# A change to a kernel

A Trainium2 kernel in Tile for eight cores. Each change is traced through the code before it is run; then its result is given, and at the end why.

## The inputs

From the reference program:

~~~python
kernel_name = 'mk_seq_postln_d1_jaxref_r2_a32420'
~~~

The reference program's inputs, by name, type and shape, before any split over the cores:

~~~text
L0_attn_x: bfloat16 [1, 8192, 512]
L0_attn_W_in: bfloat16 [512, 1536]
L0_attn_b_in: bfloat16 [1536]
L0_attn_short_w: bfloat16 [1536, 3]
L0_attn_short_b: bfloat16 [1536]
L0_attn_W1: bfloat16 [3, 64]
L0_attn_b1: bfloat16 [64]
L0_attn_f1: bfloat16 [64]
L0_attn_W2: bfloat16 [64, 64]
L0_attn_b2: bfloat16 [64]
L0_attn_f2: bfloat16 [64]
L0_attn_W3: bfloat16 [64, 512]
L0_attn_b3: bfloat16 [512]
L0_attn_filter_bias: bfloat16 [512]
L0_attn_W_out: bfloat16 [512, 512]
L0_attn_b_out: bfloat16 [512]
L0_ffn_controller: bfloat16 [512, 32, 4]
L0_ffn_f1: bfloat16 [512, 32, 4, 32]
L0_ffn_bias: bfloat16 [32, 4, 32]
L0_ffn_f2: bfloat16 [32, 4, 32, 512]
~~~

## The kernel

This version passes the check below. Parts that the changes do not touch are left out, as marked.

~~~python
import math
import numpy as np
import ml_dtypes
from concourse import mybir
import concourse.bass as bass
from concourse.libnrt import PhysicalAddress, logical_to_physical_core_id
from concourse.kernels.custom_comms.operand import get_peer_info
L = 8192
N = 2 * L
D = 512
G8 = [list(range(8))]
BF = mybir.dt.bfloat16
F32 = mybir.dt.float32
ACT = mybir.ActivationFunctionType
ALU = mybir.AluOpType
# ... lines 16 to 21 stand in the diff
    dv002V dv000A pw5 st6 dv003V dv001A wo6 bn4 ap5 di01 bn6 pw4 tr5 dv012A st7 tv5V dv013A wo7 dv011V
    pw6 dv010A ap4 in01 bn7 ap6 pw7 tr4 iv01 in00 tv4A ap7 eo07 iv00 eo04 ev07A eo05 eo06 ev04V ev05A
    eo02 sh07S eo00 ev06V ev02A eo01 sh04P sh05S lg2 ev00A ev01V sh02P sh06S eo03 mx2 sh00P tr2 sh01S
    ev03A tr3 eq2 tr6 tv2A tv3V tr7 sh03S tv6V mt2 tv7A lg1 pm2V di20 mx1 lg3 dv202A dv203V dv201A eq1
# ... lines 26 to 41 left out
def _bf(a):
    return np.ascontiguousarray(a).astype(ml_dtypes.bfloat16)
def _constants():
    n1 = np.arange(64)[:, None]
    k1 = np.arange(64)[None]
    f1 = np.exp(-2j * np.pi * n1 * (k1 + 0.5) / 128)
    F1 = _bf(np.concatenate([f1.real, f1.imag], axis=1))
    n2 = np.arange(128)[:, None, None]
    kk = np.arange(64)[None, :, None]
    k2 = np.arange(128)[None, None]
    g = np.exp(-2j * np.pi * ((n2 * (2 * kk + 1 + 256 * k2)) % (2 * N)) / (2 * N))
    G = _bf(np.stack([g.real, g.imag], axis=2).reshape(128, 64 * 256))
    a = np.arange(128)
    f = np.exp(2j * np.pi * ((a[:, None] * a[None]) % 128) / 128)
    F = _bf(np.concatenate([f.real, f.imag], axis=1))
    k = np.arange(64)[:, None, None]
# ... lines 58 to 64 stand in the diff
    phase = (np.float32(0.0001) * ang).astype(np.float32)
    c = np.cos(phase).astype(np.float32)
    s = (-np.sin(phase)).astype(np.float32)
    def split(v, n):
        out = []
        r = v.astype(np.float32)
        for _ in range(n):
            h = r.astype(ml_dtypes.bfloat16)
            out.append(h)
            r = r - h.astype(np.float32)
        return out
    pe = np.stack(split(t, 3) + split(c, 3) + split(s, 3))
    PE = np.ascontiguousarray(pe.reshape(9, 8, 1024).transpose(1, 0, 2))
    pc = np.zeros((8, 128, 16), np.float32)
# ... lines 79 to 85 left out
    DL = np.ascontiguousarray(np.broadcast_to(deltas, (128, D)))
    tie = np.linspace(0.0, 1e-6, 32).astype(np.float32)
    TIE = np.zeros((128, 32), ml_dtypes.bfloat16)
    for n, part in enumerate(split(tie, 3)):
        TIE[n] = part
    ident = np.eye(128)
    bd = (np.arange(128)[:, None] // 32 == (np.arange(64)[None] // 16)).astype(np.float32)
    F1p = np.concatenate([F1, np.zeros((64, 128), F1.dtype)], axis=0)
    CB = np.concatenate([_bf(ident), _bf(bd), F1p, F, TIE], axis=1)
    CF = DL
    return dict(CB=CB, CF=CF, G=G, H=H, PE=PE, PC=pc)
def kernel(tc, ins, outs):
    nc = tc.nc
    out = outs[0]
    cn = {k: nc.inline_tensor(v, "hyc_" + k) for k, v in _constants().items()}
    i = ins
    x = i["L0_attn_x"]
# ... lines 103 to 109 stand in the diff
    ):
        cur = [0]
        def at(shape, dt, name, off):
            return mp.tile(shape, dt, name=name, offset=int(off))
        def persist(shape, dt, name):
            sz = int(np.prod(shape[1:])) * mybir.dt.size(dt)
            t = at(shape, dt, name, cur[0])
            cur[0] += (sz + 31) // 32 * 32
            return t
        def ps(shape, dt=F32):
            return pp.tile(shape, dt, name="ps", tag="ps")
        pid = nc.sync.partition_id()
        CB = persist([128, 608], BF, "CB")
        ident = CB[:, 0:128]
        bdmask = CB[:, 128:192]
        F1 = CB[0:64, 192:320]
        Fc = CB[:, 320:576]
        tie = CB[:, 576:608]
        CF = persist([128, 512], F32, "CF")
        DL = CF[:, 0:512]
        PC = persist([128, 16], F32, "PC")
        W1e = persist([9, 64], BF, "W1e")
        W2b = persist([64, 64], BF, "W2b")
        W2f = persist([64, 64], F32, "W2f")
        hv = persist([64, 4], BF, "hv")
        hvf = persist([64, 4], F32, "hvf")
        rowA = persist([24, 128], BF, "rowA")
        rowW = persist([12, 384], BF, "rowW")
# ... lines 138 to 143 stand in the diff
        allone = persist([128, 128], BF, "allone")
        row0 = persist([128, 128], BF, "row0")
        boB = persist([128, 512], BF, "boB")
# ... lines 147 to 152 stand in the diff
        rX = cur[0]
        xT = persist([128, 4, 1152], BF, "xT")
        cur[0] = (cur[0] + 1023) // 1024 * 1024
        def region(kb):
            o = cur[0]
            cur[0] += int(kb * KB)
            return o
        rF = region(32.25)
        rG = region(32)
# ... lines 162 to 170 stand in the diff
        kt = at([128, 8, 512], BF, "kt", rZ + 16 * KB)
        vx = at([128, 8, 512], BF, "vx", rZ + 24 * KB)
        pe = at([9, 1024], BF, "pe", rA + 16 * KB)
        W3e = at([65, 512], BF, "W3e", rA + 18 * KB)
        h2 = at([65, 1024], BF, "h2", rA + 20 * KB)
        xh = at([2, 512], BF, "xh", rA + 22 * KB)
        Wst = at([128, 4, 512], BF, "Wst", rS)
        ld = nc.sync.dma_start
        ld2 = nc.scalar.dma_start
        ld3 = nc.gpsimd.dma_start
        W1 = i["L0_attn_W1"]
        Wv = i["L0_attn_W_in"]
        xv = x[0, bass.ds(pid * 1024, 1024), :].rearrange(
# ... lines 184 to 190 stand in the diff
                h, q = hq // 2, hq % 2
                ld(out=xres[:, 4 * h + 2 * q + a, :], in_=xv[h, q, a])
                if a == 0 and hq == 0:
# ... lines 194 to 200 stand in the diff
            if k == 0:
                ld2(out=W2b[:], in_=i["L0_attn_W2"][:, :])
        def hvec(c, nme):
# ... lines 204 to 206 left out
        def chrows(v, r0):
            ld3(out=rowA[r0 + 4 : r0 + 12, :], in_=v[512:1536].rearrange("(m p) -> m p", p=128))
            ld3(out=rowA[r0 : r0 + 4, :], in_=v[0:512].rearrange("(r k j) -> k r j", r=8, k=4, j=16))
        chrows(i["L0_attn_b_in"], 0)
        chrows(i["L0_attn_short_b"], 12)
        sw = i["L0_attn_short_w"]
        ld3(out=rowW[4:12, :], in_=sw[512:1536, :].rearrange("(m p) a -> m (p a)", p=128))
# ... lines 214 to 220 stand in the diff
        for c in range(4):
            ld(out=G[:, 16 * c : 16 * c + 16, :], in_=cn["G"][:, 4096 * c : 4096 * c + 4096].rearrange("p (k c) -> p k c", c=256))
        ld(out=boB[:], in_=i["L0_attn_b_out"][:].rearrange("(o d) -> o d", o=1).broadcast_to([128, 512]))
# ... lines 224 to 338 stand in the diff
            nc.vector.tensor_tensor(t[0][:], t[0][:], t[1][:], op=ALU.add)
            nc.vector.tensor_tensor(t[2][:], t[2][:], cb[:, 4:12].unsqueeze(2).broadcast_to([128, 8, 4]), op=ALU.add)
# ... lines 341 to 414 stand in the diff
                nc.tensor.matmul(p[:], lhsT=dg0[:, 3 * m + a, :], rhs=uT0[:, h, m, :, a : a + 64], start=a == 0, stop=a == 2)
            return p
        def x0_evac(h, m, p, eng):
            dst = x0s[:, h, :, m, :].rearrange("p q (b i) -> p q b i", i=32)
            src = p[:].rearrange("p (b q i) -> p q b i", q=2, i=32)
            if eng == "A":
# ... lines 421 to 566 stand in the diff
            x0_evac(1, m, bank.pop(("cv", m)), eng)
        def ga(u):
            h, q = u // 2, u % 2
            nc.vector.tensor_tensor(yg[h][:, q], yin[h][:, 4 * q : 4 * q + 4, :], x0s[:, h, q], op=ALU.mult)
        def st(T):
            p = bank["x1", T] = ps([128, 512])
            nc.tensor.matmul(p[:], lhsT=ident, rhs=xres[:, T, :], start=True, stop=False)
            nc.tensor.matmul(p[:], lhsT=row0[:], rhs=boB[:], start=False, stop=False)
        def wo(T):
            h, q, a = T // 4, T // 2 % 2, T % 2
            for k in range(4):
                nc.tensor.matmul(
                    bank["x1", T][:],
                    lhsT=yg[h][:, q, k, 128 * a : 128 * a + 128],
# ... lines 581 to 711 left out
        def se(u):
            for arm in tc.SwitchCoreId([mybir.EngineType.Pool], n=256):
                rank = arm.logical % 8
                if rank:
                    pnc, rid, mask = route_to(arm, 0)
                    for T in (2 * u, 2 * u + 1):
                        cc.remote_dma(
                            gdr[T][rank],
                            og[:, T, :],
                            remote_sem=cc.sems[T],
                            pid=pnc,
# ... lines 723 to 725 left out
        def so(T):
            ov = out[0, :, :].rearrange("(r a t h q i) d -> h q a r t i d", r=8, a=2, t=4, h=2, q=2, i=32)
            h, q, a = T // 4, T // 2 % 2, T % 2
            for arm in tc.SwitchCoreId([mybir.EngineType.Pool, mybir.EngineType.SP], n=256):
                if arm.logical % 8:
                    continue
                cc.wait_entry_barrier(synchronizes=[gdr[T][:]])
                inc = sum(bin(route_to(arm, 0, r)[2]).count("1") for r in range(1, 8))
# ... lines 734 to 759 stand in the diff
    tc.add_manual_dep(inst.ins, other.ins.name, info, reason="order of issue")
def route_to(arm, to, frm=None):
    base = arm.logical - arm.logical % 8
# ... lines 763 to 765 left out
    src = arm.pa if frm is None else addr(frm)
    p = get_peer_info(src, addr(to))
    return p.peer_pid, p.peer_routing_id, p.peer_dma_mask
~~~

## The check

Each version is built for the chip and then run in the instruction-level simulator with its race detector on. The run must end, and the outputs must be finite and agree with the reference within bounds. A version can fail by a data race, a semaphore race, a deadlock, NaN or inf, wrong values, a read of memory that it has not written, or a refusal by the build. The simulator fills memory that was never written with NaN and refuses most reads of bytes that still belong to an earlier tile. Tile gives a tile its slot at its first write; tiles of one tag take their slots in the order in which the code first writes them, while other ready work may be reordered; a deadlock over slots is found when the kernel is built. The race detector takes semaphore waits and drains, with what follows from them, as order. Queue order serves between TensorE's matmuls and transposes, except in the row-tile case below; on another engine it does not order a compute instruction's write after an earlier compute instruction's read, whatever the distance. It also counts as data races, when nothing orders them, two engines on one PSUM bank and 32-partition quadrant, reads included; two matmuls from different row tiles of one tiling mode into one bank and quadrant; and two Pool instructions in which different Q7 cores both read or both write the same 16 partitions, the cores being counted from each operand's start partition. A wait on an engine's compute instruction covers its earlier compute instructions. Most reads of SBUF or PSUM bytes last written under another tensor's name are refused, padding included.

## Change 1, to the kernel above

~~~diff
--- before.py
+++ after.py
@@ -16,6 +16,32 @@
 AX = mybir.AxisListType
 MAGIC = 12582912.0
 ORDER = (
+    """
+    xt0 kd xe0V xt2 xe2V xt4 xe4V xt6 xe6V hp he vc um50 ve um30 kv xt3 dg3 ka1 ut30 dg2 xt5 ka0 kz01V um20 ut50
+    xe5V ua30 um40 kr01 ut20 ub30P um60 kz00V ks01 um70 wx1 ut40 ua50 xt1 wx0 um10 kr00 kn01 xe1V ua40 um00 ut70
+    ub50P ua20 kb1 wx2 ks00 ut10 ua70 ub20P dg0 kn00 xt7 ua10 ub70P xe7V kz11V ub10P ut60 kb0 xe3V kr11 dg1 wx3 ut00
+    ua60 um71 ub40P ks11 kz10A ua00 ue kn11 ub60P kr10 ut71 um31 ub00V uf ed0P ed1P ko7 gt00P um61 ut31 ks10 ua71
+    ko4 gt30P ko5 kn10 kt7 um11 ut61 kt4 ub71P ko0 kt5 ko3 ko2 ut11 kt0 ko6 gt20P ko1 kt2 um21 kt1 gt10P um41 ua11
+    ut21 kt6 um01 ub11P kt3 ut41 vt0 ua21 vt1 ek vt2 vw0V ut01 xu011 ub21P ua41 xu021 vw2V xv011A um51 ub41P ua31
+    vw1A ua01 xv021A xu001 ub31P ut51 ua61 xu031 xu101 ub01V ub61P xv031V xv001A xu030 xv101A gt01V ha01 ua51 xv030A
+    gt31P ha07 ha04 hb01A gt21V ha00 ub51V ha03 hb04A ha05 xg3P hb07V ha02 hb03A gt11P ha15 hb05V hb02A ha06 ha17
+    hb15A hb06V ha11 vt5 hb17A vt6 hb00V vt4 vw5A vt3 vw6V vt7 vw4A hn01 ha10 vw7V vw3A ha14 hc07 hn00 hb10A hb14V
+    ex hc05 hb11A hd07V hc01 hd05A hc06 hd01A hc02 hd06A hc00 hd02A hc03 hd00A ha13 hd03A ha16 hb13V hc04 hb16A ha12
+    hd04A ja04 wl hb12V ja06 jb04A ja00 ja05 jb06V jb00A ja03 ja01 hn11 jb05A ja02 jb01V ja07 jb03A hc15 jb07V jb02A
+    hc14 hd15A hn10 hc17 jn00 hd14A hc12 jn01 hd17A jc00 hd12V jc02 jd00A jc01 jd02A jc03 jd01A jc04 jd03A jp001V
+    jp000P hc10 jp010V ja16 hd10A ja13 jp011V hc16 hc13 hd16A jz01V jy01P jc05 jz00V hd13A jy00V hc11 jq00A jq01V
+    jd05V jd04A jc07 jb16A jb13V jc06 jp021P jd07A ja11 hd11V ja17 jd06A ja15 jb11V ja12 jb17A ja10 jp031V jb12A
+    ja14
+    """,
+    """
+    xu100 jp030P jb15A jb10V xu111 jb14A jp020V xu020 xv111A jn10 xu000 xv100A jn11 xv020A jz02P jc10 jy02V xv000A
+    jz03V jc11 jy03V jq03A xg0V xg2P jc12 jq02V jd10A jd11V jc13 jd12A la02 jp100V jp101P jd13A la05 lb02A jp111V
+    la07 lb05A jp110V la04 lb07A jc14 jy11V jz11P lb04A jz10V jc15 jy10V jq10A jc17 jd15A jd14V jc16 jd17A jq11V
+    la00 jp120V jp121P fl0 jd16A la03 lb00A jp130V fl1 la01 lb03A jp131V la06 lb01A xu131 jz13V jy13P lb06A jz12V
+    xu110 jq13A jy12V xv131A xu010 jq12V xv110A la11 xv010A la12 lb11A xg1P la16 lb12A la13 lb16A la17 lb13A la15
+    lb17A la10 lb15A la14 lb10A xu120 lb14A xu121 xv120A ma01 xv121A ma00 mb01A ma03 mb00V ma02 mb03A ma10 mb02V
+    ma13 mb10A ey0 ma12 mb13V ma11 mb12A cw3 mb11V cw2 cx3A ey1 cw1 cx2A cw0 cx1A xu130 cx0A xv130V
+    """,
     """
     cv1 ga1 ga0 st1 cve1A st0 wo0 wo1 bn0 st3 bn1 pw0 wo3 ap0 pw1 cv2 bn3 ap1 tr0 cve2V cv0 pw3 tv0A tr1
     cve0A cv3 tv1V ap3 lg0 cve3V st2 mx0 wo2 ga2 eq0 ga3 st4 bn2 mt0 st5 pm0A wo5 pw2 di00 bn5 wo4 ap2
@@ -58,7 +84,7 @@
     t1 = np.arange(128)[None, :, None]
     t2 = np.arange(64)[None, None]
     th = 2 * np.pi * (((t1 + 128 * t2) * (2 * k + 1)) % (2 * N)) / (2 * N)
-    H = _bf(np.stack([2.0 / N * np.cos(th), -2.0 / N * np.sin(th)], axis=1).reshape(128, 128 * 64))
+    H = _bf(np.stack([2.0 / N * np.cos(th), -2.0 / N * np.sin(th)], axis=0).reshape(128, 128 * 64))
     j = (L - 1 - np.arange(L)).astype(np.float32)
     t = (j / np.float32(L - 1)).astype(np.float32)
     ang = (np.float32(2.0 * math.pi) * j / np.float32(L)).astype(np.float32)
@@ -103,7 +129,6 @@
     KB = 1024
     with (
         tc.sbuf_pool(name="main", bufs=1) as mp,
-        tc.sbuf_pool(name="tmp", bufs=2) as tp,
         tc.sbuf_pool(name="small", bufs=4) as sp,
         tc.psum_pool(name="ps", bufs=8) as pp,
         tc.tile_pool(name="dr", bufs=1, space=bass.MemoryType.DRAM) as dp,
@@ -138,6 +163,7 @@
         vec = persist([128, 60], F32, "vec")
         cb = persist([128, 12], F32, "cb")
         edge = persist([128, 2, 12], F32, "edge")
+        ends = [persist([128, 8, 4], F32, "ends%d" % a) for a in range(3)]
         fbias = persist([128, 1], BF, "fbias")
         fbiasf = persist([128, 1], F32, "fbiasf")
         half = persist([128, 1], F32, "half")
@@ -147,6 +173,7 @@
         fb = persist([128, 128], BF, "fb")
         ctrl = persist([128, 4, 128], BF, "ctrl")
         xres = persist([128, 8, 512], BF, "xres")
+        rWO = cur[0]
         WO = persist([128, 4, 512], BF, "WO")
         dg0 = persist([128, 12, 128], BF, "dg0")
         Wx0 = persist([128, 4, 4, 128], BF, "Wx0")
@@ -162,9 +189,11 @@
         rK = region(16)
         rZ = region(32)
         rA = region(24)
-        rS = region(17)
+        rS = region(16)
+        rT = region(12)
         Wvx = at([128, 4, 1024], BF, "Wvx", rF)
-        uc = [at([128, 4, 1024], BF, "uc%d" % s, rF + 16.25 * KB + 8 * KB * s) for s in range(2)]
+        uc = [at([128, 4, 1024], BF, "uc%d" % s, rF + (8, 24.25)[s] * KB) for s in range(2)]
+        uT0 = at([128, 2, 4, 8, 66], BF, "uT0", rF + 16 * KB)
         G = at([128, 64, 256], BF, "G", rG)
         xinK = at([64, 128, 64], BF, "xinK", rK)
         xinX = at([64, 128, 64], BF, "xinX", rZ)
@@ -184,7 +213,9 @@
             "(a t h q i) d -> h q a t i d", a=2, t=4, h=2, q=2, i=32
         )
         ld2(out=CB[:], in_=cn["CB"][:, :])
+        ld2(out=CF[:], in_=cn["CF"][:, :])
         nc.vector.memset(fb[:], 0.0)
+        ld(out=PC[:], in_=cn["PC"][bass.ds(pid, 1), :, :].rearrange("a p c -> (a p) c"))
         pid7 = (pid + 7) % 8
         for a in range(2):
             for hq in range(4):
@@ -194,7 +225,6 @@
                     ld(out=pe[:], in_=cn["PE"][bass.ds(pid, 1), :, :].rearrange("a k t -> (a k) t"))
             if a == 0:
                 ld(out=xh[:], in_=x[0, bass.ds(pid7 * 1024 + 1022, 2), :])
-                ld(out=PC[:], in_=cn["PC"][bass.ds(pid, 1), :, :].rearrange("a p c -> (a p) c"))
         ld2(out=W1e[:], in_=W1[:, :].unsqueeze(1).broadcast_to([3, 3, 64]))
         for k in range(4):
             ld2(out=Wvx[:, k, :], in_=Wv[128 * k : 128 * k + 128, 512:1536])
@@ -214,7 +244,6 @@
         ld3(out=rowW[0:4, :], in_=sw[0:512, :].rearrange("(r k j) a -> k r (j a)", r=8, k=4, j=16))
         hvec(2, "b2")
         hvec(3, "f2")
-        ld(out=CF[:], in_=cn["CF"][:, :])
         ld(out=W3e[0:64, :], in_=i["L0_attn_W3"][:, :])
         ld(out=W3e[64:65, :], in_=i["L0_attn_b3"][:].rearrange("(o d) -> o d", o=1))
         ld(out=Wst[:], in_=Wv[:, 0:512].rearrange("(k p) c -> p k c", p=128))
@@ -224,115 +253,182 @@
         fbv = i["L0_attn_filter_bias"][bass.ds(pid * 64, 64)].rearrange("(p o) -> p o", o=1)
         ld(out=fbias[0:64, :], in_=fbv)
         ld(out=fbias[64:128, :], in_=fbv)
+        ld(out=ctrl[:], in_=i["L0_ffn_controller"][:, :, :].rearrange("(k p) e s -> p k (e s)", p=128))
+        ld(out=fb[0:32, :], in_=i["L0_ffn_bias"][:, :, :].rearrange("e s f -> e (s f)"))
         wov = i["L0_attn_W_out"][:, :].rearrange("(r k j) o -> k r j o", r=8, k=4, j=16)
         for k in range(4):
             ld(out=WO[:, k, :], in_=wov[k])
-        ld(out=ctrl[:], in_=i["L0_ffn_controller"][:, :, :].rearrange("(k p) e s -> p k (e s)", p=128))
-        ld(out=fb[0:32, :], in_=i["L0_ffn_bias"][:, :, :].rearrange("e s f -> e (s f)"))
         nc.vector.memset(half[:], -0.5)
         nc.vector.memset(allone[:], 1.0)
         nc.vector.memset(row0[:], 0.0)
         nc.vector.memset(row0[0:1, :], 1.0)
         nc.vector.memset(h2[64:65, :], 1.0)
-        def sin_layer(z, col, c, dst):
-            zf = at([64, 512], F32, "zf%d%d" % (c, col), rA + 2 * KB * c)
-            rd = at([64, 512], F32, "rd%d%d" % (c, col), rA + 4 * KB + 2 * KB * c)
-            nc.vector.tensor_scalar(
-                zf[:], z, hvf[:, col + 1 : col + 2], hvf[:, col : col + 1], op0=ALU.mult, op1=ALU.add
-            )
-            nc.gpsimd.tensor_scalar(rd[:], zf[:], MAGIC, -MAGIC, op0=ALU.add, op1=ALU.add)
-            nc.gpsimd.tensor_tensor(zf[:], zf[:], rd[:], op=ALU.subtract)
-            nc.scalar.activation(dst, zf[:], ACT.Sin, scale=6.2831845)
+        bank = {}
+        ops = {}
+        def op(f):
+            ops[f.__name__.rstrip("_")] = f
+            return f
+        def run(names):
+            for w in names.split():
+                k = w.rstrip("ASVP0123456789")
+                ops[k](*[int(c) if c.isdigit() else c for c in w[len(k) :]])
+        def put(eng, dst, src):
+            if eng == "A":
+                nc.scalar.copy(dst, src)
+            else:
+                nc.vector.tensor_copy(dst, src)
+        def vp(eng):
+            return nc.gpsimd if eng == "P" else nc.vector
+        @op
+        def xt(T):
+            p = bank["xt", T] = ps([128, 4, 128], BF)
+            for k in range(4):
+                nc.tensor.transpose(p[:, k, :], xres[:, T, 128 * k : 128 * k + 128], ident)
+        @op
+        def xe(T, eng):
+            h, q, a = T // 4, T // 2 % 2, T % 2
+            dst = xT[:, :, 2:1026].rearrange("p k (a t h q i) -> p k a t h q i", a=2, t=4, h=2, q=2, i=32)[:, :, a, :, h, q, :]
+            put(eng, dst, bank.pop(("xt", T))[:].rearrange("p k (t i) -> p k t i", i=32))
+        @op
+        def hp():
+            p = bank["hp"] = ps([128, 4, 2], BF)
+            for k in range(4):
+                nc.tensor.transpose(p[:, k, :], xh[:, 128 * k : 128 * k + 128], ident[0:2, 0:2])
+        @op
+        def he():
+            nc.vector.tensor_scalar(xT[:, :, 0:2], bank.pop("hp")[:], PC[:, 8:9], None, op0=ALU.mult)
+        @op
+        def vc():
+            p = bank["vc"] = ps([128, 64], BF)
+            nc.tensor.transpose(p[:, 0:24], rowA[:], ident[0:24, 0:24])
+            for a in range(3):
+                nc.tensor.transpose(
+                    p[:, 24 + 12 * a : 36 + 12 * a],
+                    rowW[:].rearrange("m (p a) -> m a p", a=3)[:, a, :],
+                    ident[0:12, 0:12],
+                )
+        @op
+        def ve():
+            nc.vector.tensor_copy(vec[:], bank.pop("vc")[:, 0:60])
+            w = [vec[:, 24 + 12 * a : 36 + 12 * a] for a in range(3)]
+            bin_, tt = vec[:, 0:12], nc.vector.tensor_tensor
+            tt(edge[:, 0], w[0], w[1], op=ALU.add)
+            tt(edge[:, 1], w[0], bin_, op=ALU.mult)
+            tt(cb[:], edge[:, 0], w[2], op=ALU.add)
+            tt(edge[:, 0], edge[:, 0], bin_, op=ALU.mult)
+            tt(cb[:], cb[:], bin_, op=ALU.mult)
+            nc.vector.tensor_scalar(edge[:], edge[:], PC[:, 9:10], None, op0=ALU.mult)
+            tt(cb[:], cb[:], vec[:, 12:24], op=ALU.add)
+        def tap(m, a):
+            return vec[:, 24 + 12 * a + m : 25 + 12 * a + m]
+        @op
+        def dg(m):
+            for a in range(3):
+                nc.vector.tensor_scalar(dg0[:, 3 * m + a, :], ident, tap(m, a), None, op0=ALU.mult)
+        @op
+        def wx(k):
+            wsrc = Wst[:, k, :].rearrange("p (r m j) -> p m r j", r=8, m=4, j=16)
+            for m in range(4):
+                nc.gpsimd.tensor_copy(Wx0[:, k, m, :].rearrange("p (r j) -> p r j", j=16), wsrc[:, m])
         h1 = [at([64, 512], F32, "h1%d" % c, rA + 8 * KB + 2 * KB * c) for c in range(2)]
-        def k_vectors():
-            nc.vector.tensor_copy(W2f[:], W2b[:])
+        dec = [
+            at([128, 512], F32, "dec%d" % n, (rZ + 24 * KB + 2 * KB * n, rA + 12 * KB + 2 * KB * (n - 4), rWO + 2 * KB * (n - 6))[max(n // 2 - 1, 0)])
+            for n in range(8)
+        ]
+        @op
+        def kv():
             nc.vector.tensor_copy(hvf[:], hv[:])
             nc.vector.tensor_scalar(hvf[:, 1:4:2], hvf[:, 1:4:2], 1.0 / (2 * math.pi), None, op0=ALU.mult)
             nc.vector.tensor_tensor(hvf[:, 0:4:2], hvf[:, 0:4:2], hvf[:, 1:4:2], op=ALU.mult)
-        def k_layer1(c):
-            z1 = ps([64, 512])
-            nc.tensor.matmul(z1[:], lhsT=W1e[:], rhs=pe[:, 512 * c : 512 * c + 512], start=True, stop=True)
-            sin_layer(z1[:], 0, c, h1[c][:])
-        def k_layer2(c):
-            z2 = ps([64, 512])
-            nc.tensor.matmul(z2[:], lhsT=W2f[:], rhs=h1[c][:], start=True, stop=True)
-            sin_layer(z2[:], 2, c, h2[0:64, 512 * c : 512 * c + 512])
-        dec = [at([128, 512], F32, "dec%d" % n, rZ + 2 * KB * n) for n in range(8)]
-        def k_decay(n):
-            nc.scalar.activation(dec[n][:], DL, ACT.Exp, scale=PC[:, n : n + 1])
-        def k_out(n):
-            kp = ps([128, 512])
-            nc.tensor.matmul(kp[:], lhsT=h2[:, 128 * n : 128 * n + 128], rhs=W3e[:], start=True, stop=True)
-            nc.vector.tensor_tensor(kt[:, n, :], kp[:], dec[n][:], op=ALU.mult)
-        def x_transpose(a):
-            for hq in range(4):
-                h, q = hq // 2, hq % 2
-                T = 4 * h + 2 * q + a
-                tp4 = ps([128, 4, 128], BF)
-                for k in range(4):
-                    nc.tensor.transpose(tp4[:, k, :], xres[:, T, 128 * k : 128 * k + 128], ident)
-                dst = xT[:, :, 2:1026].rearrange("p k (a t h q i) -> p k a t h q i", a=2, t=4, h=2, q=2, i=32)[:, :, a, :, h, q, :]
-                src = tp4[:].rearrange("p k (t i) -> p k t i", i=32)
-                if hq % 2 == 0:
-                    nc.vector.tensor_copy(dst, src)
-                else:
-                    nc.scalar.copy(dst, src)
-        def vectors():
-            tps = ps([128, 64], BF)
-            nc.tensor.transpose(tps[:, 0:24], rowA[:], ident[0:24, 0:24])
-            for a in range(3):
-                nc.tensor.transpose(
-                    tps[:, 24 + 12 * a : 36 + 12 * a],
-                    rowW[:].rearrange("m (p a) -> m a p", a=3)[:, a, :],
-                    ident[0:12, 0:12],
-                )
-            nc.vector.tensor_copy(vec[:], tps[:, 0:60])
-            w = [vec[:, 24 + 12 * a : 36 + 12 * a] for a in range(3)]
-            bin_, tt = vec[:, 0:12], nc.vector.tensor_tensor
-            tt(edge[:, 0], w[0], w[1], op=ALU.add)
-            tt(cb[:], edge[:, 0], w[2], op=ALU.add)
-            tt(cb[:], cb[:], bin_, op=ALU.mult)
-            tt(cb[:], cb[:], vec[:, 12:24], op=ALU.add)
-            tt(edge[:, 0], edge[:, 0], bin_, op=ALU.mult)
-            tt(edge[:, 1], w[0], bin_, op=ALU.mult)
-            nc.vector.tensor_scalar(edge[:], edge[:], PC[:, 9:10], None, op0=ALU.mult)
-        def diags():
-            for m in range(4):
-                for a in range(3):
-                    nc.vector.tensor_scalar(
-                        dg0[:, 3 * m + a, :], ident, vec[:, 24 + 12 * a + m : 25 + 12 * a + m], None, op0=ALU.mult
-                    )
-        def wcols(m, k):
-            return Wx0[:, k, m, :] if m < 4 else Wvx[:, k, 128 * (m - 4) : 128 * (m - 4) + 128]
-        def tap(m, a):
-            return vec[:, 24 + 12 * a + m : 25 + 12 * a + m]
-        def u_conv(m, c):
-            p = ps([128, 512])
+            nc.vector.tensor_copy(W2f[:], W2b[:])
+        @op
+        def kd():
+            for n in range(8):
+                nc.scalar.activation(dec[n][:], DL, ACT.Exp, scale=PC[:, n : n + 1])
+        @op
+        def ka(c):
+            p = bank["k", 0, c] = ps([64, 512])
+            nc.tensor.matmul(p[:], lhsT=W1e[:], rhs=pe[:, 512 * c : 512 * c + 512], start=True, stop=True)
+        @op
+        def kb(c):
+            p = bank["k", 1, c] = ps([64, 512])
+            nc.tensor.matmul(p[:], lhsT=W2f[:], rhs=h1[c][:], start=True, stop=True)
+        zfs, rds = {}, {}
+        @op
+        def kz(l, c, eng):
+            zf = zfs[c] = at([64, 512], F32, "zf%d%d" % (l, c), rA + 2 * KB * c)
+            z = bank.pop(("k", l, c))[:]
+            f, b = hvf[:, 2 * l + 1 : 2 * l + 2], hvf[:, 2 * l : 2 * l + 1]
+            if eng == "A":
+                nc.scalar.activation(zf[:], z, ACT.Identity, scale=f, bias=b)
+            else:
+                nc.vector.tensor_scalar(zf[:], z, f, b, op0=ALU.mult, op1=ALU.add)
+        @op
+        def kr(l, c):
+            rd = rds[c] = at([64, 512], F32, "rd%d%d" % (l, c), rA + 4 * KB + 2 * KB * c)
+            nc.vector.tensor_scalar(rd[:], zfs[c][:], MAGIC, -MAGIC, op0=ALU.add, op1=ALU.add)
+        @op
+        def ks(l, c):
+            nc.vector.tensor_tensor(zfs[c][:], zfs[c][:], rds[c][:], op=ALU.subtract)
+        @op
+        def kn(l, c):
+            dst = h2[0:64, 512 * c : 512 * c + 512] if l else h1[c][:]
+            nc.scalar.activation(dst, zfs[c][:], ACT.Sin, scale=6.2831845)
+        @op
+        def ko(n):
+            p = bank["ko", n] = ps([128, 512])
+            nc.tensor.matmul(p[:], lhsT=h2[:, 128 * n : 128 * n + 128], rhs=W3e[:], start=True, stop=True)
+        @op
+        def kt_(n):
+            nc.vector.tensor_tensor(kt[:, n, :], bank.pop(("ko", n))[:], dec[n][:], op=ALU.mult)
+        def taps(j):
+            o = (rS + 4 * KB, rT)[j // 4] + 3 * KB * (j % 4)
+            return [at([128, 512], BF, "tap%d%d" % (a, j), o + KB * a)[:, 0:510] for a in range(3)]
+        tps = {}
+        @op
+        def um(j, c):
+            p = bank["u", j] = ps([128, 512])
             for k in range(4):
                 nc.tensor.matmul(
-                    p[:], lhsT=wcols(m, k), rhs=xT[:, k, 510 * c : 510 * c + 512], start=k == 0, stop=k == 3
+                    p[:],
+                    lhsT=Wvx[:, k, 128 * j : 128 * j + 128],
+                    rhs=xT[:, k, 510 * c : 510 * c + 512],
+                    start=k == 0,
+                    stop=k == 3,
                 )
-            o = uc[m // 8][:, m % 4, 510 * c : 510 * c + 510]
-            t = tp.tile([128, 512], F32, name="t", tag="Xq")[:, 0:510]
-            nc.scalar.activation(t[:], p[:, 2:512], ACT.Identity, scale=tap(m, 2), bias=cb[:, m : m + 1])
-            if c == 0 or m % 2:
-                s0 = tp.tile([128, 1024], BF, name="s0", tag="P1")[:, 0:510]
-                s1 = tp.tile([128, 1024], BF, name="s1", tag="P2")[:, 0:510]
-                nc.scalar.activation(s0[:], p[:, 0:510], ACT.Identity, scale=tap(m, 0))
-                nc.vector.scalar_tensor_tensor(s1[:], p[:, 1:511], tap(m, 1), t[:], op0=ALU.mult, op1=ALU.add)
-                (nc.vector if c else nc.gpsimd).tensor_tensor(o, s1[:], s0[:], op=ALU.add)
-            else:
-                nc.vector.scalar_tensor_tensor(t[:], p[:, 1:511], tap(m, 1), t[:], op0=ALU.mult, op1=ALU.add)
-                nc.vector.scalar_tensor_tensor(o, p[:, 0:510], tap(m, 0), t[:], op0=ALU.mult, op1=ALU.add)
-            if c == 0:
-                o = o[:, 0:2]
-                nc.gpsimd.tensor_tensor(o, o, edge[:, :, m], op=ALU.add)
-        def u_end():
-            p = ps([128, 8, 8])
-            for m in range(4, 12):
+        @op
+        def ut(j, c):
+            p, m = bank["u", j], j + 4
+            t, s0, _ = tps[j] = taps(j)
+            nc.scalar.activation(t, p[:, 2:512], ACT.Identity, scale=tap(m, 2), bias=cb[:, m : m + 1])
+            nc.scalar.activation(s0, p[:, 0:510], ACT.Identity, scale=tap(m, 0))
+        @op
+        def ua(j, c):
+            t, _, s1 = tps[j]
+            nc.vector.scalar_tensor_tensor(s1, bank.pop(("u", j))[:, 1:511], tap(j + 4, 1), t, op0=ALU.mult, op1=ALU.add)
+        @op
+        def ub(j, c, eng):
+            _, s0, s1 = tps[j]
+            vp(eng).tensor_tensor(uc[j // 4][:, j % 4, 510 * c : 510 * c + 510], s1, s0, op=ALU.add)
+        @op
+        def ed(s, eng):
+            o = uc[s][:, :, 0:2]
+            vp(eng).tensor_tensor(o, o, edge[:, :, 4 + 4 * s : 8 + 4 * s].rearrange("p t m -> p m t"), op=ALU.add)
+        @op
+        def ue():
+            p = bank["ue"] = ps([128, 8, 8])
+            for j in range(8):
                 for k in range(4):
-                    nc.tensor.matmul(p[:, m - 4, 0:6], lhsT=wcols(m, k), rhs=xT[:, k, 1020:1026], start=k == 0, stop=k == 3)
-            t = [tp.tile([128, 8, 4], F32, name="e%d" % a) for a in range(3)]
+                    nc.tensor.matmul(
+                        p[:, j, 0:6],
+                        lhsT=Wvx[:, k, 128 * j : 128 * j + 128],
+                        rhs=xT[:, k, 1020:1026],
+                        start=k == 0,
+                        stop=k == 3,
+                    )
+        @op
+        def uf():
+            t, p = ends, bank.pop("ue")
             for a in range(3):
                 wa = vec[:, 28 + 12 * a : 36 + 12 * a].unsqueeze(2).broadcast_to([128, 8, 4])
                 nc.vector.tensor_tensor(t[a][:], p[:, :, a : a + 4], wa, op=ALU.mult)
@@ -341,74 +437,149 @@
             for s in range(2):
                 ms = slice(4 * s, 4 * s + 4)
                 nc.vector.tensor_tensor(uc[s][:, :, 1020:1024], t[0][:, ms], t[2][:, ms], op=ALU.add)
-        def gated(ct, c):
+        @op
+        def gt(ct, c, eng):
             sl = slice(510 * c, 510 + 514 * c)
             o = uc[0][:, ct, sl]
-            (nc.vector if c else nc.gpsimd).tensor_tensor(o, o, uc[1][:, ct, sl], op=ALU.mult)
-        def vx_transpose(n):
-            p = ps([128, 4, 128], BF)
+            vp(eng).tensor_tensor(o, o, uc[1][:, ct, sl], op=ALU.mult)
+        @op
+        def vt(n):
+            p = bank["vt", n] = ps([128, 4, 128], BF)
             for ct in range(4):
                 nc.tensor.transpose(p[:, ct, :], uc[0][:, ct, 128 * n : 128 * n + 128], ident)
-            dst = vx[:, n, :].rearrange("p (c j) -> p c j", j=128)
-            if n % 2:
-                nc.vector.tensor_copy(dst, p[:])
+        @op
+        def vw(n, eng):
+            put(eng, vx[:, n, :].rearrange("p (c j) -> p c j", j=128), bank.pop(("vt", n))[:])
+        sent = {}
+        def send(c, key, sem, dst, src, pattern, sizes=None):
+            inc = c.remote_dma_broadcast_einops(dst, src, remote_sem=c.sems[sem], rearrange=pattern, sizes=sizes)
+            sent[key] = c.last_trigger
+            c.wait_inc(c.sems[sem], inc, acquire=[dst])
+        A2A = "R p n (S c) -> S (R n) p c"
+        cc1 = cc2 = None
+        @op
+        def ek():
+            send(cc1, "k", 0, xinK[:], kt[:], A2A)
+        @op
+        def ex():
+            send(cc1, "x", 1, xinX[:], vx[:], A2A)
+        AT = {f: [at([128, 64, 3, 32], BF, "A%s%d" % (f, hc), rA + 12 * KB * hc) for hc in range(2)] for f in "hj"}
+        Ks = [at([128, 64, 2, 32], BF, "Ks%d" % hc, rS + 8 * KB * hc) for hc in range(2)]
+        Xqs = [at([128, 16, 2, 32], BF, "Xq%d" % u, rT + 2 * KB * (u % 2)) for u in range(8)]
+        Ps = [[at([128, 16, 2, 32], BF, "P%d%d" % (r, u), rT + 4 * KB + 2 * KB * (2 * r + u % 2)) for u in range(8)] for r in range(2)]
+        Z = [at([128, 3, 64, 32], BF, "Z%d" % hc, rZ + (16, 0)[hc] * KB) for hc in range(2)]
+        C = at([128, 128, 64], BF, "C", rF)
+        def transform(f, xin):
+            def s1(hc, c4):
+                p = bank[f, "s1", hc, c4] = ps([128, 4, 2, 64])
+                for c in range(4):
+                    nc.tensor.matmul(p[:, c], lhsT=xin[:, :, 32 * hc + 4 * c4 + c], rhs=F1, start=True, stop=True)
+            def s1e(hc, c4, eng):
+                dst = AT[f][hc][:, :, 1:3, 4 * c4 : 4 * c4 + 4].rearrange("p k r c -> p c r k")
+                put(eng, dst, bank.pop((f, "s1", hc, c4))[:])
+            def s1n(hc, k4):
+                A, ksl = AT[f][hc], slice(32 * k4, 32 * k4 + 32)
+                nc.vector.tensor_scalar(A[:, ksl, 0, :], A[:, ksl, 2, :], -1.0, None, op0=ALU.mult)
+            def s2(hc, k8):
+                A = AT[f][hc]
+                p = bank[f, "s2", hc, k8] = ps([128, 8, 2, 32])
+                for kk in range(8):
+                    k = 8 * k8 + kk
+                    nc.tensor.matmul(p[:, kk], lhsT=G[:, k, 0:128], rhs=A[:, k, 1:3, :], start=True, stop=False)
+                    nc.tensor.matmul(p[:, kk], lhsT=G[:, k, 128:256], rhs=A[:, k, 0:2, :], start=False, stop=True)
+            ops.update({f + "a": s1, f + "b": s1e, f + "n": s1n, f + "c": s2})
+        transform("h", xinK)
+        transform("j", xinX)
+        @op
+        def hd(hc, k8, eng):
+            put(eng, Ks[hc][:, 8 * k8 : 8 * k8 + 8], bank.pop(("h", "s2", hc, k8))[:])
+        @op
+        def jd(hc, k8, eng):
+            Xq = Xqs[4 * hc + k8 // 2]
+            put(eng, Xq[:, 8 * (k8 % 2) : 8 * (k8 % 2) + 8], bank.pop(("j", "s2", hc, k8))[:])
+        @op
+        def jp(hc, q, r, eng):
+            u = 4 * hc + q
+            kb_ = Ks[hc][:, 16 * q : 16 * q + 16, r : r + 1, :].broadcast_to([128, 16, 2, 32])
+            vp(eng).tensor_tensor(Ps[r][u][:], Xqs[u][:], kb_, op=ALU.mult)
+        @op
+        def jy(hc, q, eng):
+            u = 4 * hc + q
+            vp(eng).tensor_tensor(Z[hc][:, 1, 16 * q : 16 * q + 16, :], Ps[0][u][:, :, 0], Ps[1][u][:, :, 1], op=ALU.subtract)
+        @op
+        def jz(hc, q, eng):
+            u = 4 * hc + q
+            vp(eng).tensor_tensor(Z[hc][:, 2, 16 * q : 16 * q + 16, :], Ps[0][u][:, :, 1], Ps[1][u][:, :, 0], op=ALU.add)
+        @op
+        def jq(hc, q, eng):
+            z = Z[hc][:, :, 16 * q : 16 * q + 16]
+            if eng == "A":
+                nc.scalar.activation(z[:, 0], z[:, 2], ACT.Identity, scale=-1.0)
             else:
-                nc.scalar.copy(dst, p[:])
-        A2A = "R p n (S c) -> S (R n) p c"
-        x_transpose(0)
-        hp = ps([128, 4, 2], BF)
-        for k in range(4):
-            nc.tensor.transpose(hp[:, k, :], xh[:, 128 * k : 128 * k + 128], ident[0:2, 0:2])
-        nc.vector.tensor_scalar(xT[:, :, 0:2], hp[:], PC[:, 8:9], None, op0=ALU.mult)
-        k_vectors()
-        k_layer1(0)
-        k_layer1(1)
-        vectors()
-        u_conv(4, 0)
-        for n in range(8):
-            k_decay(n)
-        u_conv(8, 0)
-        k_layer2(0)
-        k_layer2(1)
-        u_conv(5, 0)
-        x_transpose(1)
-        u_conv(9, 0)
-        for j, m in enumerate((6, 10, 7, 11)):
-            k_out(2 * j)
-            k_out(2 * j + 1)
-            u_conv(m, 0)
-        exchange(tc, xinK[:], kt[:], A2A)
-        for ct in range(4):
-            gated(ct, 0)
-        for m in (4, 8, 5, 9, 6, 10, 7, 11):
-            u_conv(m, 1)
-        u_end()
-        for ct in range(4):
-            gated(ct, 1)
-        for n in range(8):
-            vx_transpose(n)
-        sent = exchange(tc, xinX[:], vx[:], A2A)
-        for k in range(4):
-            wsrc = Wst[:, k, :].rearrange("p (r m j) -> p m r j", r=8, m=4, j=16)
-            for m in range(4):
-                nc.gpsimd.tensor_copy(Wx0[:, k, m, :].rearrange("p (r j) -> p r j", j=16), wsrc[:, m])
-        nc.vector.tensor_copy(fbiasf[:], fbias[:])
-        diags()
-        uT0 = at([128, 2, 4, 8, 66], BF, "uT0", rF + 8 * KB)
+                nc.vector.tensor_scalar(z[:, 0], z[:, 2], -1.0, None, op0=ALU.mult)
+        @op
+        def la(hc, c4):
+            p = bank["l", hc, c4] = ps([128, 4, 128])
+            for c in range(4):
+                ch = 4 * c4 + c
+                for z0, f in ((1, 0), (0, 128)):
+                    nc.tensor.matmul(
+                        p[:, c], lhsT=Z[hc][:, z0 : z0 + 2, :, ch].rearrange("p r k -> p (r k)"), rhs=Fc[:, f : f + 128], start=f == 0, stop=f > 0
+                    )
+        @op
+        def lb(hc, c4, eng):
+            dst = C[:, :, 32 * hc + 4 * c4 : 32 * hc + 4 * c4 + 4].rearrange("p t c -> p c t")
+            put(eng, dst, bank.pop(("l", hc, c4))[:])
+        H = at([128, 128, 64], BF, "H", rK)
+        f1w = at([128, 4, 4096], BF, "f1w", rG)
+        f1v = i["L0_ffn_f1"][:, :, :, :].rearrange("(k p) e s f -> p k (e s f)", p=128)
+        @op
+        def wl():
+            after(tc, ld(out=H[:], in_=cn["H"][:, :].rearrange("p (t u) -> p t u", u=64)), sent["x"])
+        @op
+        def fl(k):
+            return ld(out=f1w[:, k, :], in_=f1v[:, k, :])
+        Ys = [at([128, 8, 256], BF, "Y%d" % h, rZ + 4 * KB * h) for h in range(2)]
+        yin = [at([128, 8, 256], BF, "yin%d" % h, rZ + (12, 28)[h] * KB) for h in range(2)]
+        yg = [at([128, 2, 4, 256], BF, "yg%d" % h, rZ + 16 * KB + 4 * KB * h) for h in range(2)]
+        @op
+        def ma(h, tb):
+            p = bank["m", h, tb] = ps([128, 8, 64])
+            for t in range(8):
+                for q in range(2):
+                    t1 = 64 * h + 32 * q + 8 * tb + t
+                    nc.tensor.matmul(
+                        p[64 * q : 64 * q + 64, t, :], lhsT=C[:, t1, :], rhs=H[:, t1, :], start=True, stop=True
+                    )
+        @op
+        def mb(h, tb, eng):
+            dst = Ys[h][:].rearrange("p s (u t) -> p t s u", t=32)[:, 8 * tb : 8 * tb + 8]
+            src = bank.pop(("m", h, tb))[:].rearrange("p t (s u) -> p t s u", u=8)
+            if eng == "A":
+                nc.scalar.activation(dst, src, ACT.Identity, bias=fbiasf[:])
+            else:
+                nc.vector.tensor_scalar(dst, src, fbiasf[:], None, op0=ALU.add)
+        @op
+        def ey(h):
+            send(cc2, "y", h, yin[h][:], Ys[h][:], "R (a j) S c -> S (R j) a c", sizes={"j": 16})
         x0s = at([128, 2, 2, 4, 256], BF, "x0s", rF + 24.25 * KB)
-        def x0_u(h, m, c):
-            p = ps([128, 4, 66])
+        @op
+        def xu(h, m, c):
+            p = bank["xu", h, m, c] = ps([128, 4, 66])
             for k in range(4):
                 src = xT[:, k, 64 * h : 64 * h + 1024].rearrange("p (b s) -> p b s", s=128)
                 nc.tensor.matmul(p[:], lhsT=Wx0[:, k, m, :], rhs=src[:, 4 * c : 4 * c + 4, 0:66], start=k == 0, stop=k == 3)
-            dst = uT0[:, h, m, 4 * c : 4 * c + 4, :]
-            if h == 0 or m % 2 == 0:
+        @op
+        def xv_(h, m, c, eng):
+            dst, p = uT0[:, h, m, 4 * c : 4 * c + 4, :], bank.pop(("xu", h, m, c))
+            if eng == "A":
                 nc.scalar.activation(dst, p[:], ACT.Identity, bias=vec[:, m : m + 1])
             else:
                 nc.vector.tensor_scalar(dst, p[:], vec[:, m : m + 1], None, op0=ALU.add)
-            if h == 0 and c == 0:
-                edge = uT0[:, 0, m, 0, 0:2]
-                nc.gpsimd.tensor_scalar(edge, edge, PC[:, 8:9], None, op0=ALU.mult)
+        @op
+        def xg(m, eng):
+            first = uT0[:, 0, m, 0, 0:2]
+            vp(eng).tensor_scalar(first, first, PC[:, 8:9], None, op0=ALU.mult)
         def x0_mm(h, m):
             p = ps([128, 512])
             for a in range(3):
@@ -421,146 +592,37 @@
                 nc.scalar.activation(dst, src, ACT.Identity, bias=vec[:, 12 + m : 13 + m])
             else:
                 nc.vector.tensor_scalar(dst, src, vec[:, 12 + m : 13 + m], None, op0=ALU.add)
-        def x0_conv(h, m):
-            x0_evac(h, m, x0_mm(h, m), "A")
-        def x0_list(h):
-            us = [lambda m=m, c=c: x0_u(h, m, c) for m in range(4) for c in range(2)]
-            return us + [lambda m=m: x0_conv(h, m) for m in range(4)]
-        x0_units = iter(x0_list(0))
-        def fill(n=1):
-            for _ in range(n):
-                f = next(x0_units, None)
-                if f:
-                    f()
-        def s1(xin, A, hc):
-            for c4 in range(8):
-                p = ps([128, 4, 2, 64])
-                for c in range(4):
-                    nc.tensor.matmul(p[:, c], lhsT=xin[:, :, 32 * hc + 4 * c4 + c], rhs=F1, start=True, stop=True)
-                dst = A[:, :, 1:3, 4 * c4 : 4 * c4 + 4].rearrange("p k r c -> p c r k")
-                for r in range(2):
-                    if r == 0:
-                        nc.scalar.copy(dst[:, :, r], p[:, :, r])
-                    else:
-                        nc.vector.tensor_copy(dst[:, :, r], p[:, :, r])
-            for k4 in range(2):
-                ksl = slice(32 * k4, 32 * k4 + 32)
-                nc.vector.tensor_scalar(A[:, ksl, 0, :], A[:, ksl, 2, :], -1.0, None, op0=ALU.mult)
-        def s2(A, k8):
-            p = ps([128, 8, 2, 32])
-            for kk in range(8):
-                k = 8 * k8 + kk
-                nc.tensor.matmul(p[:, kk], lhsT=G[:, k, 0:128], rhs=A[:, k, 1:3, :], start=True, stop=False)
-                nc.tensor.matmul(p[:, kk], lhsT=G[:, k, 128:256], rhs=A[:, k, 0:2, :], start=False, stop=True)
-            return p
-        AK = [at([128, 64, 3, 32], BF, "AK%d" % hc, rA + 12 * KB * hc) for hc in range(2)]
-        Ks = [at([128, 64, 2, 32], BF, "Ks%d" % hc, rS + 8 * KB * hc) for hc in range(2)]
-        for hc in range(2):
-            s1(xinK, AK[hc], hc)
-        for hc in range(2):
-            for k8 in range(8):
-                p = s2(AK[hc], k8)
-                ksl = slice(8 * k8, 8 * k8 + 8)
-                if k8 % 2 == 0:
-                    nc.scalar.copy(Ks[hc][:, ksl], p[:])
-                else:
-                    nc.vector.tensor_copy(Ks[hc][:, ksl], p[:])
-        H = at([128, 128, 64], BF, "H", rK)
-        after(tc, ld(out=H[:], in_=cn["H"][:, :].rearrange("p (t u) -> p t u", u=64)), sent)
-        AXt = [at([128, 64, 3, 32], BF, "AX%d" % hc, rA + 12 * KB * hc) for hc in range(2)]
-        ZA = [at([128, 64, 2, 32], BF, "ZA%d" % hc, rZ + 16 * KB * hc) for hc in range(2)]
-        ZB = [at([128, 64, 2, 32], BF, "ZB%d" % hc, rZ + 16 * KB * hc + 8 * KB) for hc in range(2)]
-        C = at([128, 128, 64], BF, "C", rA)
-        def mult(hc):
-            for q in range(4):
-                Xq = tp.tile([128, 16, 2, 32], BF, name="Xq")
-                for kk in range(2):
-                    p = s2(AXt[hc], 2 * q + kk)
-                    nc.scalar.copy(Xq[:, 8 * kk : 8 * kk + 8], p[:])
-                ksl = slice(16 * q, 16 * q + 16)
-                fill(2)
-                K_, za, zb = Ks[hc], ZA[hc], ZB[hc]
-                P1 = tp.tile([128, 16, 2, 32], BF, name="P1")
-                P2 = tp.tile([128, 16, 2, 32], BF, name="P2")
-                for P, r in ((P1, 0), (P2, 1)):
-                    kb = K_[:, ksl, r : r + 1, :].broadcast_to([128, 16, 2, 32])
-                    nc.vector.tensor_tensor(P[:], Xq[:], kb, op=ALU.mult)
-                nc.vector.tensor_tensor(za[:, ksl, 0, :], P1[:, :, 0], P2[:, :, 1], op=ALU.subtract)
-                nc.vector.tensor_tensor(za[:, ksl, 1, :], P1[:, :, 1], P2[:, :, 0], op=ALU.add)
-                nc.gpsimd.tensor_copy(zb[:, ksl, 1, :], za[:, ksl, 0, :])
-                nc.vector.tensor_scalar(zb[:, ksl, 0, :], za[:, ksl, 1, :], -1.0, None, op0=ALU.mult)
-        def s3(hc):
-            for c4 in range(8):
-                p = ps([128, 4, 128])
-                for c in range(4):
-                    ch = 4 * c4 + c
-                    for z, f in ((ZA, 0), (ZB, 128)):
-                        nc.tensor.matmul(
-                            p[:, c],
-                            lhsT=z[hc][:, :, :, ch].rearrange("p k r -> p (k r)"),
-                            rhs=Fc[:, f : f + 128],
-                            start=f == 0,
-                            stop=f > 0,
-                        )
-                dst = C[:, :, 32 * hc + 4 * c4 : 32 * hc + 4 * c4 + 4].rearrange("p t c -> p c t")
-                if c4 % 2 == 0:
-                    nc.scalar.copy(dst, p[:])
-                else:
-                    nc.vector.tensor_copy(dst, p[:])
-        for hc in range(2):
-            s1(xinX, AXt[hc], hc)
-        mult(0)
-        mult(1)
-        s3(0)
-        s3(1)
-        fill(99)
-        f1w = at([128, 4, 4096], BF, "f1w", rG)
-        f1v = i["L0_ffn_f1"][:, :, :, :].rearrange("(k p) e s f -> p k (e s f)", p=128)
-        for k in range(4):
-            ld(out=f1w[:, k, :], in_=f1v[:, k, :])
-        Ys = [at([128, 8, 256], BF, "Y%d" % h, rZ + 4 * KB * h) for h in range(2)]
-        yin = [at([128, 8, 256], BF, "yin%d" % h, rZ + 8 * KB + 4 * KB * h) for h in range(2)]
-        yg = [at([128, 2, 4, 256], BF, "yg%d" % h, rZ + 16 * KB + 4 * KB * h) for h in range(2)]
-        for h in range(2):
-            for tb in range(4):
-                p = ps([128, 8, 64])
-                for t in range(8):
-                    for q in range(2):
-                        t1 = 64 * h + 32 * q + 8 * tb + t
-                        nc.tensor.matmul(
-                            p[64 * q : 64 * q + 64, t, :], lhsT=C[:, t1, :], rhs=H[:, t1, :], start=True, stop=True
-                        )
-                dst = Ys[h][:].rearrange("p s (u t) -> p t s u", t=32)[:, 8 * tb : 8 * tb + 8]
-                src = p[:].rearrange("p t (s u) -> p t s u", u=8)
-                for hh in range(2):
-                    tsl = slice(4 * hh, 4 * hh + 4)
-                    if hh == 0:
-                        nc.scalar.activation(dst[:, tsl], src[:, tsl], ACT.Identity, bias=fbiasf[:])
-                    else:
-                        nc.vector.tensor_scalar(dst[:, tsl], src[:, tsl], fbiasf[:], None, op0=ALU.add)
-            sent = exchange(tc, yin[h][:], Ys[h][:], "R (a j) S c -> S (R j) a c", sizes={"j": 16})
-        for f in x0_list(1)[:8]:
-            f()
+        @op
+        def cw(m):
+            bank["cw", m] = x0_mm(0, m)
+        @op
+        def cx(m, eng):
+            x0_evac(0, m, bank.pop(("cw", m)), eng)
+        nc.vector.tensor_copy(fbiasf[:], fbias[:])
+        ET = mybir.EngineType
+        engines = {ET.PE, ET.Activation, ET.DVE, ET.Pool, ET.SP}
+        with tc.manual_schedule(engines=engines):
+            with tc.collective(replica_groups=G8, shared_outs=[xinK[:], xinX[:]], sems=2) as cc1:
+                run(ORDER[0])
+            with tc.collective(replica_groups=G8, shared_outs=[yin[0][:], yin[1][:]], sems=2) as cc2:
+                run(ORDER[1])
+        for k in range(2, 4):
+            after(tc, fl(k), sent["y"])
         f2w = [at([128, 8, 512], BF, "f2w%d" % k, rF + 8 * KB * k) for k in range(4)]
         f2v = i["L0_ffn_f2"][:, :, :, :].rearrange("(b e) s f d -> (e s f) b d", b=32)
         for k in range(4):
-            after(tc, ld(out=f2w[k][:], in_=f2v[:, 8 * k : 8 * k + 8, :]), sent)
+            after(tc, ld(out=f2w[k][:], in_=f2v[:, 8 * k : 8 * k + 8, :]), sent["y"])
         x1 = xres
         og = xres
         gdr = [dp.tile([8, 128, 512], BF, name="gdr%d" % T) for T in range(8)]
         dT = [at([128, 4, 128, 8], BF, "dT%d" % u, (rA, rK)[u // 2] + 8 * KB * (u % 2)) for u in range(4)]
         inn = [at([128, 32, 32], BF, "inn%d" % u, rA + 16 * KB + 2 * KB * u) for u in range(4)]
         int2 = [at([128, 8, 512], BF, "int2%d" % u, (rZ, rS)[u // 2] + 8 * KB * (u % 2)) for u in range(4)]
-        x1T = [at([128, 4, 256], BF, "x1T%d" % u, rZ + 24 * KB + 2 * KB * u) for u in range(4)]
+        x1T = [at([128, 4, 256], BF, "x1T%d" % u, (rZ + 24 * KB, rX + 4 * KB)[u // 2] + 2 * KB * (u % 2)) for u in range(4)]
         pmT = [at([128, 256], BF, "pmT%d" % u, rX + 512 * u) for u in range(4)]
         pms = [at([128, 2, 128], BF, "pm%d" % u, rX + 2 * KB + 512 * u) for u in range(4)]
         bd8 = bdmask[:, 0:64:2]
-        bank, mvs, rss, cc = {}, {}, {}, None
-        def put(eng, dst, src):
-            if eng == "A":
-                nc.scalar.copy(dst, src)
-            else:
-                nc.vector.tensor_copy(dst, src)
+        mvs, rss, cc = {}, {}, None
         def cv(m):
             bank["cv", m] = x0_mm(1, m)
         def cve(m, eng):
@@ -734,26 +796,15 @@
                 cc.wait_inc(cc.sems[T], inc, acquire=[gdr[T][:]])
                 nc.sync.dma_start(out=ov[h, q, a, 1:8], in_=gdr[T][1:8].rearrange("r (t i) d -> r t i d", i=32))
                 nc.sync.dma_start(out=ov[h, q, a, 0], in_=og[:, T, :])
-        ops = dict(
+        ops.update(
             cv=cv, cve=cve, ga=ga, st=st, wo=wo, bn=bn, pw=pw, ap=ap, tr=tr, tv=tv, lg=lg, mx=mx, eq=eq, mt=mt, pm=pm, di=di,
             dv=dv, iv=iv, eo=eo, ev=ev, sh=sh, co=co, fb=fb_, fp=fp, fa=fa, se=se, so=so,
         )
         ops["in"] = in_
-        def run(names):
-            for w in names.split():
-                k = w.rstrip("ASVP0123456789")
-                ops[k](*[int(c) if c.isdigit() else c for c in w[len(k) :]])
-        ET = mybir.EngineType
-        with tc.manual_schedule(engines={ET.PE, ET.Activation, ET.DVE, ET.Pool, ET.SP}):
-            run(ORDER[0])
+        with tc.manual_schedule(engines=engines):
+            run(ORDER[2])
             with tc.collective(replica_groups=G8, shared_outs=[g[:] for g in gdr], sems=8) as cc:
-                run(ORDER[1])
-def exchange(tc, dst, src, pattern, sizes=None):
-    with tc.collective(replica_groups=G8, shared_outs=[dst], sems=1) as cc:
-        (recv,) = cc.sems
-        inc = cc.remote_dma_broadcast_einops(dst, src, remote_sem=recv, rearrange=pattern, sizes=sizes)
-        cc.wait_inc(recv, inc, acquire=[dst])
-        return cc.last_trigger
+                run(ORDER[3])
 def after(tc, inst, other, sync=True):
     kind, why = mybir.DependencyClass, mybir.DependencyReason
     info = mybir.DependencyInfo(kind.Sync, why.DATA) if sync else mybir.DependencyInfo(kind.NoSync, why.SCHED_ONLY)
~~~

### Trace

1. The diff, hunk by hunk.
 - ORDER gains two schedules in front; the old two become ORDER[2] and ORDER[3].
 - H is stacked on axis 0 instead of 1.
 - Pool `tmp` is gone. `ends` (three [128,8,4] F32) and `rWO` are added.
 - rS goes from 17 to 16 KB and rT (12 KB) is new. uc moves to rF+8 and rF+24.25, uT0 to rF+16.
 - CF moves to second place on the ACT queue and PC to the front of SP; ctrl and fb go ahead of WO.
 - Straight-line code becomes ops run under `manual_schedule`. dec moves to vx's bytes, rA+12 and rWO.
 - ZA/ZB become Z with three planes; C moves to rF; yin moves to rZ+12 and rZ+28.
 - Exchanges become cc1 (k and x, two semaphores) and cc2 (y, two semaphores). x1T's upper half moves to rX+4 KB.

2. H. Before, row = 2k+r; now row = 64r+k. Does C carry the same order? `la` uses `Z[hc][:, z0 : z0 + 2, :, ch].rearrange("p r k -> p (r k)")`, so C's partition is 64r+k. Z's plane stride is 64·32 elements and k's is 32, so the merge is uniform. Planes are 0 = -im (`jq`), 1 = re (`jy`), 2 = im (`jz`). z0=1 gives (re, im) with F's real half, z0=0 gives (-im, re) with the imaginary half, as ZA and ZB gave. The permutation is matched.

3. Space. `tmp` held three tags × 2 × 2 KB = 12 KB plus the small e tiles. Now rT is 12 KB, ends 384 B, and rS is 1 KB smaller. The total does not grow.

4. First stage on rF, rS, rT. Wvx is rF 0..8, uc0 8..16, uT0 16..24.25 (2·4·8·66·2 = 8448 B), uc1 24.25..32.25. Taps for j 0..3 lie at rS 4..16, above Wst's 4 KB; those for j 4..7 fill rT. Is a tap reused too early? `ut31` follows `ub30P`; `ut01` follows `ub00V`; `ut51` follows `ub50P`. Ks begins at `hd07V`, after `ub01V`, the last low tap. Xqs and Ps on rT begin with `jd01A` and `jp001V`, after `ub51V`. Closed.

5. Gating. `ed0P ed1P` stand after all eight c=0 `ub`s and `uf`; `gt00P` follows. `vt0` to `vt2` need columns below 384, covered by gt c=0. `vt3` reaches column 511, so needs c=1: `gt01V gt31P gt21V gt11P` all precede `vt5` and `vt3`. `uf` supplies 1020..1023 and c=1 `ub` supplies 510..1019. Closed. In `ve`, cb takes edge0 + w2 before edge0 is multiplied by the bias, so the algebra is unchanged.

6. Transforms. First trip: hb 01,04,07,03,05,02,06,00 precede `hn01` and `hn00`; `hc07` needs hn01, `hc01` needs hn00, and both come later. Second half: hb15..hb12 are complete before `hn11`. For j, jb04..jb02 are complete before `jn00`; `jb15A jb10V` and `jb14A` stand before `jn10`. A's j tiles replace the h ones: `jb04A` follows `hc04`, the last hc0; `jb16A` follows `hc11`, the last hc1. Closed.

7. Product rings. Xq u and u+2 share bytes. u0 is read by `jp001V jp000P` before `jd05V` fills u2. u2 is read by `jp021P` and `jp020V`, both before `jd10A` fills u4. P u0 is read by `jz00V jy00V` before `jp021P`. Closed. Pool operands in jp, jy and xg are SBUF, which the Trainium skill's PSUM page requires; the PSUM readers in the strings end in A or V or are DVE lines.

8. rZ. xinX is 0..16, kt 16..24, vx 24..32, Z0 16..28, Z1 0..12. Z0's first write `jz01V` follows both sends. Z1's first write `jz10V` follows `ja14`, xinX's last read. yin0 (12..16) and yin1 (28..32) touch neither Z; cc2 opens after ORDER[0], so xinX and vx have had their last reads listed. Ys 0..8 comes after all `la`. x1T's upper half lies in xT, whose last read is `xu130`. Closed on the printed lines.

9. G and f1w share rG. `fl0` is placed after `jc16`, the last G read; `fl2` and `fl3` follow the y send. H over xinK: `wl` comes after `ha12`, the last ha. C at rF 0..16 starts at `lb02A`, after every `um` and `vt`. uT0 edges: `xg0V` follows `xv000A`, `xg2P` follows `xv020A`, `xg3P` follows `xv030A`, `xg1P` follows `xv010A`, all before `cw`. Closed.

10. dec. n=0..3 sit on vx 24..32, read by kt0..kt3 before `vw0V`. n=4,5 sit at rA 12..16, beyond h1 (8..12) and before pe (16). n=6,7 sit at rWO, 2 KB each: exactly WO's 4096 B. Yet `ld(out=WO[:, k, :], in_=wov[k])` is printed before `kd`, and WO is wanted late. Does WO take the bytes first? If it did, dec6 would wait for WO's release, which follows work downstream of kt6, and the build would find a deadlock.

11. The slot is given at first write, and ready work may be reordered. WO is now last on SP in the prologue, behind PC, eight xres loads, pe, xh, W3e, Wst, four G pieces, boB, fbias, ctrl and fb. dec needs only CF, now second on ACT, and PC, now first on SP; `kd` is the second op of the schedule. By the Trainium skill's ScalarE page one activation of 512 costs about 0.7 µs, so dec7 falls some 6 µs after kd begins. If dec takes the bytes first, WO's load waits for `kt6` and `kt7`, blocking no prologue load behind it, and `wo0` later reads WO written under its own name. The order of the two first writes is a matter of scheduled time; the moves of CF, PC and WO favour dec, but the lines do not prove it.

12. PSUM and semaphores. Each bank is popped by its last reader, and the readers wait only on earlier-listed work, so eight slots drain. Each send uses its own semaphore and its own wait. Tap values are now bf16 where some were F32, a rounding of the size already taken by s0 and s1.

13. Weighing. Data flow, indices and overlaps close. The riskiest access is dec6/dec7 on WO's bytes, a possible slot deadlock, held off by WO being last on SP while CF and PC come first. The forecast is a pass, with deadlock the main alternative.

Verdict before the run: it passes the check (chance of passing: 66 in 100).

### Result

The version deadlocked.

~~~text
concourse.bass_interp.DeadlockException: Deadlock detected!
Tile ps_399 (needed by I-400, InstMatmult from kernel.py::286) is waiting for a slot of tag 'ps' (without tag= or offset=, a tile's tag is its name) of pool 'ps' (bufs=8); all of that tag's slots are held by ps_302, ps_315, ps_324, ps_347, ps_351, ps_363, ps_376, ps_384.
Tile dec6_209 (needed by I-270, InstActivation from kernel.py::347) is waiting for a slot of tag 'offset=16832 bytes=2048 bufs=1 align_bytes=32' of pool 'main' (bufs=1); live tiles on the bytes of that tag's free slots: WO_132.
If the tiles on a line above must be live at the same time, raise bufs= for their tag or give some of them another tag.
If tiles on the same bytes must be live at the same time, give one of them other bytes, for example with offset= or a larger ring window.
Core 0, ins I-271, InstActivation from kernel.py::347 deadlocked waiting for instruction I-270, InstActivation from kernel.py::347 to start in instruction I-271
Core 0, ins I-337, InstActivation from kernel.py::403 deadlocked waiting for instruction I-271, InstActivation from kernel.py::347 to start in instruction I-337
Core 0, ins I-338, InstActivation from kernel.py::404 deadlocked waiting for instruction I-337, InstActivation from kernel.py::403 to start in instruction I-338
Core 0, ins I-359, InstActivation from kernel.py::403 deadlocked waiting for instruction I-338, InstActivation from kernel.py::404 to start in instruction I-359
Core 0, ins I-360, InstActivation from kernel.py::404 deadlocked waiting for instruction I-359, InstActivation from kernel.py::403 to start in instruction I-360
Core 0, ins I-362, InstTensorScalarPtr from kernel.py::408 deadlocked waiting for instruction I-337, InstActivation from kernel.py::403 to complete in instruction I-362
Core 0, ins I-362, InstTensorScalarPtr from kernel.py::408 deadlocked waiting for instruction I-338, InstActivation from kernel.py::404 to complete in instruction I-362
[cut]
~~~

## Trying a fix

Step 10's deadlock: I-270 wants dec6_209's bytes, held by WO_132; first writes keep program order, whatever step 11's timing. ACT then stalls at I-271 and I-337, so ps_399 starves. Setting dec6/dec7 on rWO did it; WO's load must be written after `kt6` and `kt7`, so in `wl`.

~~~diff
--- before.py
+++ after.py
@@ -257,6 +257,4 @@
         ld(out=fb[0:32, :], in_=i["L0_ffn_bias"][:, :, :].rearrange("e s f -> e (s f)"))
         wov = i["L0_attn_W_out"][:, :].rearrange("(r k j) o -> k r j o", r=8, k=4, j=16)
-        for k in range(4):
-            ld(out=WO[:, k, :], in_=wov[k])
         nc.vector.memset(half[:], -0.5)
         nc.vector.memset(allone[:], 1.0)
@@ -536,4 +534,6 @@
         @op
         def wl():
+            for k in range(4):
+                ld(out=WO[:, k, :], in_=wov[k])
             after(tc, ld(out=H[:], in_=cn["H"][:, :].rearrange("p (t u) -> p t u", u=64)), sent["x"])
         @op
~~~

dec6 and dec7 become the first tiles on rWO; WO's load in `wl` waits only for `kt6` and `kt7`, both listed earlier, and every `wo` stands in ORDER[2]. No byte is added. At the stall eight PSUM tiles were live only because `ua30` could not run; in list order the count up to there stays at seven or less. Left over is the risk of a race or value fault in the long rewritten schedule that the build's deadlock hid. Chance of passing: 77 in 100.

The patched version passed the check.

The pass confirms that the slot cycle is gone and that it hid no second fault the check can see; the patched version was not run on a chip. The patch cures the fault and keeps dec6 and dec7 on `rWO`, giving up WO's early load. "must be written after `kt6` and `kt7`" is too strong: after `kd`'s first writes is enough, and beside the later `fl(k)` loop is another place.

## Why change 1 failed

Tile keeps the first writes of overlapping placed tiles in program order, each waiting for the last use of the tiles written earlier on its bytes; this is settled from the tools' source. The load of WO was written in the prologue and `kd` inside the schedule, so dec6 had to wait for the last `wo`, and the fixed queues reach that only through work that needs ACT past `kd`. Before the change every `dec` stood at `rZ + 2 * KB * n`, off WO's bytes.

On a chip. The build stops while the instructions are being ordered, so no program exists and nothing reaches a chip.

The trace in hindsight. The leaning of step 11 is wrong. Step 10 had found the exact pair and asked the right question, but step 11 answered it with "the moves of CF, PC and WO favour dec", an estimate of run time. Time does not decide here: the program order of the two first writes does, and the reordering of ready work does not change it. The move of WO to the end of the prologue loads still left it before `with tc.manual_schedule`, where `kd` stands. Step 11 admitted "the lines do not prove it", and step 13 still forecast a pass.

Step 12's "eight slots drain" holds for the listed order, but only if ACT gets past `kd`; the fixed queue carried its stall into PSUM. The patched version shows that the rest of the schedule passes once WO is written later.

Three details of the trace are false without touching the result. In step 4 the first write of an Xq tile is `jd00A`, not `jd01A`; it too stands after `ub51V`. In step 8 the first write of Z1 is `jy11V`, not `jz10V`; it too stands after `ja14`. In step 7 `ut` also reads PSUM, on ACT and without a letter in its name.

To carry over. When a change lays one tile placed by offset on the bytes of another, compare the places of the two first writes in the code, not their likely times. The tile written later waits for the last use of the one written earlier; follow the queues from there to see whether that use can still be reached.
